# A change to a kernel

A Trainium2 kernel in Tile for eight cores. Each change is traced through the code before it is run; then its result is given, and at the end why.

## The inputs

From the reference program:

~~~python
kernel_name = 'mk_vit_tower_d1_tok_img1024_r4_5ddfb6'
~~~

The reference program's inputs, by name, type and shape, before any split over the cores:

~~~text
x: bfloat16 [128, 3, 224, 224]
L0_tok_W: bfloat16 [256, 768]
L0_tok_b: bfloat16 [256]
L0_attn_w_lqkv: bfloat16 [128, 384]
L0_attn_b_lqkv: bfloat16 [384]
L0_attn_w_gqkv: bfloat16 [128, 384]
L0_attn_b_gqkv: bfloat16 [384]
L0_attn_w_comp: bfloat16 [1024, 256]
L0_attn_b_comp: bfloat16 [256]
L0_attn_w_lproj: bfloat16 [128, 128]
L0_attn_b_lproj: bfloat16 [128]
L0_attn_w_gproj: bfloat16 [128, 128]
L0_attn_b_gproj: bfloat16 [128]
L0_attn_w_gate: bfloat16 [256, 2]
L0_attn_b_gate: bfloat16 [2]
L0_ffn_w_gate: bfloat16 [1024, 256]
L0_ffn_w_up: bfloat16 [1024, 256]
L0_ffn_w_down: bfloat16 [256, 1024]
~~~

## The kernel

This version passes the check below.

~~~python
import numpy as np
import ml_dtypes
import concourse.bass as bass
from concourse import mybir
from concourse.libnrt import (
    PhysicalAddress,
    get_dma_mask_from_physical,
    logical_to_physical_core_id,
)
F32 = mybir.dt.float32
BF16 = mybir.dt.bfloat16
FP16 = mybir.dt.float16
ACT = mybir.ActivationFunctionType
OP = mybir.AluOpType
AX = mybir.AxisListType.X
NIMG = 16
NTOK = 3136
NT = 25
BIG = -1.0e30
MAGIC = 1536.0
EPS_LN = 1e-5
def input_shard_spec():
    return {"x": (("core_a", "core_b", "hbm"), None, None, None)}
BOUNDS = {"l": (0, 32, 64, 96, 128, 160, 192, 193, 194, 195, 196), "g": (0, 25, 49, 74, 98, 123, 147, 172, 196)}
SELW = 240
SPLIT = {"l": (96, 128), "g": (98, 98)}
def _consts():
    n = np.arange(196)
    q, k = n[:, None], n[None, :]
    sel = np.zeros((128, SELW), np.float32)
    for g in range(4):
        for i in range(32):
            sel[32 * g + i, 104 + i] = 1.0
    bparts, boff = [sel], SELW
    kl = np.zeros((128, 128), np.float32)
    for g in range(4):
        for r in range(11):
            kl[r, 32 * g + 16 + r] = 1.0
    vm = np.ones((128, 4), np.float32)
    vm[0:60, 1] = 0.0
    hparts = [np.eye(128, dtype=np.float32), kl, vm]
    info = {}
    for name in ("l", "g"):
        bounds = BOUNDS[name]
        nblk = len(bounds) - 1
        blk = np.searchsorted(np.array(bounds), n, side="right") - 1
        qr = np.zeros((128, 196), np.float32)
        for i in range(nblk):
            qr[1 + i] = blk == i
        qr[32] = 1.0
        if name == "l":
            M = k > q
            BM = blk[None, :] > blk[:, None]
        else:
            img = n // 49
            diff = img[None, :] != img[:, None]
            M = diff | (k > q)
            BM = diff | (blk[None, :] > blk[:, None])
        kr = np.zeros((128, 196), np.float32)
        kr[0] = 1.0
        for i in range(nblk):
            kr[1 + i] = np.where(BM[bounds[i]], -30000.0, 0.0)
        hparts += [qr, kr]
        R = M & ~BM
        strips = []
        for swap in range(2):
            lst = []
            cut = bounds.index(SPLIT[name][swap])
            for rng in (range(0, cut), range(cut, nblk)):
                ent = []
                for b in rng:
                    lo, hi = bounds[b], bounds[b + 1]
                    if hi - lo == 1:
                        continue
                    blkm = R[lo:hi, lo:hi]
                    assert R[lo:hi].sum() == blkm.sum()
                    a = np.zeros((32, hi - lo), np.float32)
                    a[:hi - lo] = np.where(blkm.T if swap else blkm, BIG, 0.0)
                    bparts.append(np.tile(np.concatenate([a, a], axis=1), (4, 1)))
                    ent.append((lo, hi, boff))
                    boff += 2 * (hi - lo)
                lst.append(ent)
            strips.append(lst)
        info[name] = strips
    cb = np.concatenate(bparts, axis=1).astype(ml_dtypes.bfloat16)
    ch = np.concatenate(hparts, axis=1).astype(np.float16)
    return cb, ch, info
def kernel(tc, ins, outs):
    from contextlib import ExitStack
    with ExitStack() as es:
        _body(tc, ins, outs, es)
def _body(tc, ins, outs, es):
    from contextlib import ExitStack
    nc = tc.nc
    x = ins["x"]
    out = outs[0][:, :, :].rearrange("b n c -> (b n) c")
    V, S, G, P = nc.vector, nc.scalar, nc.gpsimd, nc.tensor
    pid = nc.sync.partition_id()
    cb, ch, minfo = _consts()
    cbd = nc.inline_tensor(cb, name="kconstb")
    chd = nc.inline_tensor(ch, name="kconsth")
    const = es.enter_context(tc.tile_pool(name="const", bufs=1))
    work = es.enter_context(tc.tile_pool(name="work", bufs=2))
    small = es.enter_context(tc.tile_pool(name="small", bufs=4))
    sc = es.enter_context(tc.tile_pool(name="sc", bufs=3, space=bass.MemoryType.PSUM))
    mm = es.enter_context(tc.tile_pool(name="mm", bufs=2, space=bass.MemoryType.PSUM))
    def mmt(dt=F32, n=512):
        return mm.tile([128, n], dt, name="mmt", tag="mm")
    def sct():
        return sc.tile([128, 2, 512], F32, name="sct", tag="sc")
    ctb = const.tile([128, cb.shape[1]], BF16, name="ctb")
    cth = const.tile([128, ch.shape[1]], FP16, name="cth")
    wraw = const.tile([128, 2, 768], BF16, name="wraw")
    nc.sync.dma_start(out=wraw[:], in_=ins["L0_tok_W"][:, :].rearrange("(n p) d -> p n d", p=128))
    nc.sync.dma_start(out=cth[:], in_=chd[:, :])
    sel = ctb[:, 0:SELW]
    ident16 = cth[:, 0:128]
    kl = cth[:, 128:256]
    qrow = {"l": cth[:, 260:456], "g": cth[:, 652:848]}
    krow = {"l": cth[:, 456:652], "g": cth[:, 848:1044]}
    vmask = const.tile([128, 2], F32, name="vmask")
    V.tensor_copy(out=vmask[:], in_=cth[:, 256:258])
    identb = const.tile([128, 128], BF16, name="identb")
    V.tensor_copy(out=identb[:], in_=ident16)
    ones = const.tile([128, 128], BF16, name="ones")
    V.memset(ones[:], 1.0)
    ones16 = const.tile([128, 128], FP16, name="ones16")
    V.memset(ones16[:], 1.0)
    onesf = const.tile([128, 128], F32, name="onesf")
    V.memset(onesf[:], 1.0)
    mhalf = const.tile([128, 4], F32, name="mhalf")
    V.memset(mhalf[:], -0.5)
    h = const.tile([128, NT, 256], F32, name="h")
    xT = const.tile([128, 2, NTOK], FP16, name="xT")
    OT = const.tile([128, NTOK], FP16, name="OT")
    OgT = const.tile([128, NTOK], FP16, name="OgT")
    segs = [(4 * k, min(4 * k + 4, NT)) for k in range(7)]
    SEGROWS = 20
    xes = ExitStack()
    xpool = xes.enter_context(tc.tile_pool(name="xpool", bufs=1))
    wtok = xpool.tile([128, 16, 256], BF16, name="wtok")
    NXB = 3
    xbufs = [xpool.tile([128, SEGROWS * 224], BF16, name=f"xs{k}") for k in range(NXB)]
    btok = small.tile([128, 2], BF16, name="btok")
    nc.sync.dma_start(out=btok[:], in_=ins["L0_tok_b"][:].rearrange("(n p) -> p n", p=128))
    def fill(k, p0, eng):
        t = xbufs[k]
        if eng is G:
            G.memset(t[p0:p0 + 32, :], 1.0)
        else:
            V.memset(t[p0:p0 + 32, :], 0.0)
            V.memset(t[p0:p0 + 32, :].rearrange("p (t j) -> p t j", j=16)[:, :, 0:1], 1.0)
    fill(0, 32, V)
    fill(0, 96, G)
    stg = xpool.tile([128, 8, 2, 2, 64], BF16, name="stg")
    G.memset(stg[:, :, :, :, 48:64], 0.0)
    def load_seg(s):
        t0, t1 = segs[s]
        xs = xbufs[s % NXB]
        base = []
        for half in range(2):
            a0, a1 = t0 + 2 * half, min(t0 + 2 * half + 2, t1)
            if a0 >= a1:
                continue
            r0, r1 = 128 * a0 // 14, -(-min(128 * a1, NTOK) // 14)
            base.append(14 * r0)
            r = r0
            while r < r1:
                b, nh = divmod(r, 14)
                e = min(r1, (b + 1) * 14)
                n = e - r
                for c in range(3):
                    src = x[b, c, :, :].rearrange("(nh i) w -> i nh w", i=16)[:, nh:nh + n, :]
                    d0 = (r - r0) * 224
                    p0 = 64 * half + 16 * c
                    nc.sync.dma_start(out=xs[p0:p0 + 16, d0:d0 + n * 224].rearrange("p (r w) -> p r w", w=224), in_=src)
                r = e
        return xs, base
    loads = {0: load_seg(0)}
    nc.sync.dma_start(out=ctb[:], in_=cbd[:, :])
    def prep_tok():
        for hf in range(2):
            for dup in range(2):
                for n in range(2):
                    src = wraw[:, n, :].rearrange("p (c j) -> p j c", j=16)[:, 8 * hf:8 * hf + 8, :]
                    V.tensor_copy(out=stg[:, :, n, dup, 0:48], in_=src)
            for dup in range(2):
                if hf == 0:
                    V.tensor_copy(out=stg[:, 0, :, dup, 48], in_=btok[:])
                else:
                    V.memset(stg[:, 0, :, dup, 48:49], 0.0)
            for j4 in range(2 * hf, 2 * hf + 2):
                ps = mmt(BF16, 1024)
                for jj in range(4):
                    for n in range(2):
                        P.transpose(ps[:, jj * 256 + n * 128:jj * 256 + n * 128 + 128], stg[:, 4 * (j4 % 2) + jj, n, :, :].rearrange("p s c -> p (s c)"), identb[:])
                psv = ps[:, :].rearrange("p (j o) -> p j o", j=4)
                S.copy(out=wtok[0:64, 4 * j4:4 * j4 + 4, :], in_=psv[0:64])
                V.tensor_copy(out=wtok[64:128, 4 * j4:4 * j4 + 4, :], in_=psv[64:128])
        fill(1, 32, V)
        fill(1, 96, G)
        fill(2, 32, V)
        fill(2, 96, G)
    def rstd_of(mv, nb, np_):
        rs = small.tile([128, 4], F32, name="rs")
        ve = small.tile([128, 4], F32, name="ve")
        G.tensor_scalar_add(ve[:np_, :nb], mv[:np_, :nb, 1], EPS_LN)
        G.tensor_tensor(out=rs[:np_, :nb], in0=ve[:np_, :nb], in1=mhalf[:np_, :nb], op=OP.pow)
        ng = small.tile([128, 4], F32, name="ng")
        G.tensor_scalar_mul(ng[:np_, :nb], mv[:np_, :nb, 0], -1.0)
        nm = small.tile([128, 4], F32, name="nm")
        G.tensor_tensor(out=nm[:np_, :nb], in0=ng[:np_, :nb], in1=rs[:np_, :nb], op=OP.mult)
        return rs, nm
    def tokw(i):
        return min(128, NTOK - 128 * i)
    seg_done = [False] * 7
    def seg_job(s):
        t0, t1 = segs[s]
        xs, base = loads[s]
        mv = small.tile([128, 4, 2], F32, name="mv1")
        ps = sct()
        nb = t1 - t0
        for q in range(min(2, nb)):
            for j in range(16):
                for half in range(2):
                    i = t0 + 2 * half + q
                    if i >= t1:
                        continue
                    w = tokw(i)
                    kk = 64
                    off = 16 * (128 * i - base[half])
                    p0 = 64 * half
                    lhs = xs[p0:p0 + kk, off:off + 16 * w].rearrange("p (t j) -> p t j", j=16)[:, :, j]
                    P.matmul(ps[:w, half, q * 256:(q + 1) * 256], lhs, wtok[p0:p0 + kk, j, :], start=(j == 0), stop=(j == 15))
                if j % 4 == 3 and j < 15:
                    yield
            if q == 0:
                yield
        yield
        if s + NXB < 7:
            loads[s + NXB] = load_seg(s + NXB)
        w0 = tokw(t0)
        for i in range(t0, t1):
            q, half = (i - t0) % 2, (i - t0) // 2
            st = small.tile([128, 6], F32, name="st")
            V.bn_stats(out=st[:w0, :], in_=ps[:w0, half, q * 256:(q + 1) * 256])
            V.bn_aggr(out=mv[:w0, i - t0, :], in_=st[:w0, :])
        if nb == 4:
            S.copy(out=h[:, t0:t1, :].rearrange("p (a q) c -> p a (q c)", a=2), in_=ps[:])
        else:
            S.copy(out=h[:w0, t0, :], in_=ps[:w0, 0, 0:256])
        rs, nm = rstd_of(mv, nb, w0)
        xns = []
        for i in range(t0, t1):
            w = tokw(i)
            xn = work.tile([128, 256], FP16, name="xn1", bufs=8)
            G.tensor_scalar(out=xn[:w, :], in0=h[:w, i, :], scalar1=rs[:w, i - t0:i - t0 + 1], scalar2=nm[:w, i - t0:i - t0 + 1], op0=OP.mult, op1=OP.add)
            xns.append(xn)
        for _ in range(8):
            yield
        pst = mmt(FP16, 1024)
        psv = pst[:].rearrange("p (c k) -> p c k", c=2)
        tot = 0
        for i in range(t0, t1):
            w = tokw(i)
            xn = xns[i - t0]
            for c in range(2):
                P.transpose(psv[:, c, tot:tot + w], xn[:w, c * 128:(c + 1) * 128], ident16[:w, :w])
            tot += w
        S.copy(out=xT[:, :, 128 * t0:128 * t0 + tot], in_=psv[:, :, :tot])
        seg_done[s] = True
        yield
    prep_tok()
    for s in range(1, NXB):
        loads[s] = load_seg(s)
    def attn_weights(wname, bname, tag):
        raw = const.tile([128, 384], BF16, name="raw" + tag)
        nc.sync.dma_start(out=raw[:], in_=ins[wname][:, :])
        wq = const.tile([128, 256], BF16, name="wq" + tag)
        wk = const.tile([128, 256], BF16, name="wk" + tag)
        V.memset(wq[:], 0.0)
        V.memset(wk[:], 0.0)
        v8 = lambda t: t.rearrange("p (h d) -> p h d", d=16)
        p8 = lambda t: t.rearrange("p (h d) -> p h d", d=32)[:, :, 0:16]
        V.tensor_scalar_mul(p8(wq[:]), v8(raw[:, 0:128]), 0.25)
        V.tensor_copy(out=p8(wk[:]), in_=v8(raw[:, 128:256]))
        br = const.tile([1, 384], BF16, name="br" + tag)
        nc.sync.dma_start(out=br[:], in_=ins[bname][:].unsqueeze(0))
        row = const.tile([1, 256], BF16, name="brow" + tag)
        V.memset(row[:], 0.0)
        V.tensor_scalar_mul(p8(row[:]), v8(br[:, 0:128]), 0.25)
        ps = mmt()
        P.matmul(ps[:, 0:1], br[:, 256:384], ones[0:1, 0:1], start=True, stop=True)
        bias = const.tile([128, 1], F32, name="bias" + tag)
        V.tensor_copy(out=bias[:], in_=ps[:, 0:1])
        klq = const.tile([128, 2, 128], FP16, name="klq" + tag)
        for t in range(2):
            V.tensor_copy(out=klq[:, t, :], in_=kl)
            V.tensor_copy(out=klq[32:33, t, :], in_=row[:, t * 128:(t + 1) * 128])
        return dict(wq=wq, wk=wk, wv=raw[:, 256:384], bv=bias[:, 0:1], klq=klq, qr=qrow[tag], kr=krow[tag], strips=minfo[tag])
    wl = attn_weights("L0_attn_w_lqkv", "L0_attn_b_lqkv", "l")
    wg_ = attn_weights("L0_attn_w_gqkv", "L0_attn_b_gqkv", "g")
    wcomp = const.tile([128, 8, 128], BF16, name="wcomp")
    nc.sync.dma_start(out=wcomp[:], in_=ins["L0_attn_w_comp"][:, 128:256].rearrange("(n p) c -> p n c", p=128))
    bcr = const.tile([1, 128], BF16, name="bcr")
    nc.sync.dma_start(out=bcr[:], in_=ins["L0_attn_b_comp"][128:256].unsqueeze(0))
    ps = mmt()
    P.matmul(ps[:, 0:1], bcr[:], ones[0:1, 0:1], start=True, stop=True)
    bcomp = const.tile([128, 1], F32, name="bcomp")
    V.tensor_copy(out=bcomp[:], in_=ps[:, 0:1])
    wgb = const.tile([128, 256, 2], BF16, name="wgb")
    nc.sync.dma_start(out=wgb[:], in_=ins["L0_attn_w_gate"][:, :].unsqueeze(0).to_broadcast([128, 256, 2]))
    wgd = const.tile([128, 256], F32, name="wgd")
    V.tensor_sub(out=wgd[:], in0=wgb[:, :, 0], in1=wgb[:, :, 1])
    bgb = const.tile([128, 2], BF16, name="bgb")
    nc.sync.dma_start(out=bgb[:], in_=ins["L0_attn_b_gate"][:].unsqueeze(0).to_broadcast([128, 2]))
    hbg = const.tile([128, 1], F32, name="hbg")
    V.tensor_sub(out=hbg[:], in0=bgb[:, 0:1], in1=bgb[:, 1:2])
    V.tensor_scalar_mul(hbg[:], hbg[:], 0.5)
    bm = const.tile([128, 257], FP16, name="bm")
    V.memset(bm[:], 0.0)
    brow = const.tile([1, 257], F32, name="browp")
    dlc = const.tile([1, 2], F32, name="dlc")
    def proj_weights(k, wname, bname, tag):
        wst = work.tile([128, 128], BF16, name="wst", bufs=1)
        nc.sync.dma_start(out=wst[:], in_=ins[wname][:, :])
        wp = const.tile([128, 129], FP16, name="wp" + tag)
        o0, fc = (1, 0) if k else (0, 128)
        wd = wgd[:, k * 128:(k + 1) * 128]
        V.tensor_copy(out=wp[:, o0:o0 + 128], in_=wst[:])
        tmp = work.tile([128, 128], F32, name="foldtmp")
        V.tensor_tensor(out=tmp[:], in0=wst[:], in1=wd, op=OP.mult)
        fs = small.tile([128, 1], F32, name="fs")
        V.tensor_reduce(out=fs[:], in_=tmp[:], axis=AX, op=OP.add)
        V.tensor_copy(out=wp[:, fc:fc + 1], in_=fs[:])
        bp = const.tile([1, 128], BF16, name="bp" + tag)
        nc.sync.dma_start(out=bp[:], in_=ins[bname][:].unsqueeze(0))
        V.tensor_copy(out=brow[:, k * 128:k * 128 + 128], in_=bp[:])
        tmp2 = work.tile([1, 128], F32, name="foldtmp2")
        V.tensor_tensor(out=tmp2[:], in0=bp[:], in1=wd[0:1, :], op=OP.mult)
        V.tensor_reduce(out=dlc[:, k:k + 1], in_=tmp2[:], axis=AX, op=OP.add)
        return wp
    wpl = proj_weights(0, "L0_attn_w_lproj", "L0_attn_b_lproj", "l")
    wpg = proj_weights(1, "L0_attn_w_gproj", "L0_attn_b_gproj", "g")
    V.tensor_tensor(out=brow[:, 256:257], in0=dlc[:, 0:1], in1=dlc[:, 1:2], op=OP.add)
    V.tensor_copy(out=bm[0:1, :], in_=brow[:])
    V.tensor_tensor(out=bm[32:33, :], in0=brow[:], in1=bm[0:1, :], op=OP.subtract)
    warmrow = const.tile([128, 512], BF16, name="warmrow")
    G.memset(warmrow[:], 0.0)
    TILE0 = (0, 68)
    vaugs = {"l": [], "g": []}
    pts_ = {"l": [], "g": []}
    mscs = []
    for kind, nbuf in (("l", 5), ("g", 2)):
        for b in range(nbuf):
            va = const.tile([128, 2, 8, 17], FP16, name=f"vaug{kind}{b}")
            G.memset(va[:], 1.0)
            if kind == "l":
                V.tensor_scalar_mul(va[:, 1, :, 16], va[:, 1, :, 16], vmask[:, 1:2])
            vaugs[kind].append(va)
    for kind, nbuf in (("l", 2), ("g", 1)):
        for b in range(nbuf):
            p0 = const.tile([128, 4, 2, 196], FP16, name=f"pt0{kind}{b}")
            p1 = const.tile([128, 4, 2, 128], FP16, name=f"pt1{kind}{b}")
            G.memset(p0[:], 1.0)
            G.memset(p1[:], 0.0 if kind == "l" else 1.0)
            pts_[kind].append((p0, p1))
    for b in range(3):
        mc = const.tile([128, 2, 2, 4, 32], FP16, name=f"msc{b}")
        G.memset(mc[:], 0.0)
        mscs.append(mc)
    pending = []
    def score_tile(lhs, rhs, r0, c0, ncol, strips, hp, post):
        sps = sct()
        mms = []
        first = True
        for lo, hi, off in strips:
            for gi in range(2):
                r = slice(32 * (2 * hp + gi), 32 * (2 * hp + gi) + 32)
                view = sps[:, gi, 0:2 * ncol].rearrange("p (t k) -> p t k", t=2)
                msk = ctb[r, off:off + 2 * (hi - lo)].rearrange("p (t k) -> p t k", t=2)
                mms.append((view[:, :, lo - c0:hi - c0], sel[r, 104 - (lo - r0):104 - (lo - r0) + 128], msk, first, False))
            first = False
        for t in range(2):
            for gi in range(2):
                r = slice(32 * (2 * hp + gi), 32 * (2 * hp + gi) + 32)
                mms.append((sps[:, gi, t * ncol:(t + 1) * ncol], lhs[r, t, r0:r0 + 128], rhs[r, t, c0:c0 + ncol], False, t == 1))
        pending.append((mms, lambda: post(sps)))
    def flush():
        k = 0
        while any(k < len(m) for m, _ in pending):
            for m, _ in pending:
                for o, l, r, st, sp in m[k:k + 2]:
                    P.matmul(o, l, r, start=st, stop=sp, skip_group_check=True)
            k += 2
        for _, post in pending:
            post()
        pending.clear()
    unit_done = {}
    def warm(ps, n):
        if n:
            P.matmul(ps[:, 0:n], identb[:], warmrow[:, 0:n], start=True, stop=True, skip_group_check=True)
    def unit_job(idx, key, src, w, OTd):
        glob = key[0] == "g"
        kd = key[0]
        kn_ = sum(u[0] == kd for u in units[:idx])
        va, msc = vaugs[kd][kn_ % len(vaugs[kd])], mscs[idx % 3]
        ptb = pts_[kd][kn_ % len(pts_[kd])]
        if glob:
            src = src()
        qps = mmt()
        warm(qps, 512)
        for t in range(2):
            P.matmul(qps[:, t * 196:(t + 1) * 196], w["wq"][:, t * 128:(t + 1) * 128], src, start=True, stop=False)
            P.matmul(qps[:, t * 196:(t + 1) * 196], w["klq"][:, t, :], w["qr"], start=False, stop=True)
        q0 = work.tile([128, 2, 196], FP16, name="q0", bufs=4)
        S.copy(out=q0[:], in_=qps[:, 0:392].rearrange("p (t n) -> p t n", t=2))
        kps = mmt()
        for t in range(2):
            P.matmul(kps[:, t * 196:(t + 1) * 196], w["wk"][:, t * 128:(t + 1) * 128], src, start=True, stop=False)
            P.matmul(kps[:, t * 196:(t + 1) * 196], kl, w["kr"], start=False, stop=True)
        kT = work.tile([128, 2, 196], FP16, name="kT", bufs=5)
        S.copy(out=kT[:], in_=kps[:, 0:392].rearrange("p (t n) -> p t n", t=2))
        yield
        yield
        vps = mmt()
        for ki in range(2):
            P.matmul(vps[:, ki * 128:(ki + 1) * 128], src[:, TILE0[ki]:TILE0[ki] + 128], w["wv"], start=True, stop=True)
        vv = vps[:, 0:256].rearrange("p (k h d) -> p k h d", k=2, d=16)
        if glob:
            S.copy(out=va[:, :, :, 0:16], in_=vv)
        else:
            S.copy(out=va[:, 0, :, 0:16], in_=vv[:, 0])
            S.activation(out=va[:, 1, :, 0:16], in_=vv[:, 1], func=ACT.Copy, scale=vmask[:, 1:2])
        yield
        yield
        sq, split = SPLIT[kd]
        for qi in range(2):
            ko, kn = (98 * qi, 98) if glob else (0, (sq, 196)[qi])
            for hp in range(2):
                hs = 1 - hp
                def rowmax(sps, qi=qi, hs=hs, kn=kn):
                    V.tensor_reduce(
                        out=msc[:, qi, :, 2 * hs:2 * hs + 2, 16].rearrange("p t g -> p g t"),
                        in_=sps[:, :, 0:2 * kn].rearrange("p g (t k) -> p g t k", t=2),
                        axis=AX, op=OP.max, negate=True)
                score_tile(q0, kT, TILE0[qi], ko, kn, w["strips"][0][qi], hs, rowmax)
                yield
        yield
        yield
        mps = mmt()
        warm(mps, 512)
        P.matmul(mps[:, 0:392], ident16, q0[:].rearrange("p t n -> p (t n)"), start=True, stop=False, skip_group_check=True)
        for qi in range(2):
            for t in range(2):
                m0, m1 = ((0, sq), (sq, 196))[qi]
                P.matmul(mps[:, t * 196 + m0:t * 196 + m1], msc[:, qi, t, :, :].rearrange("p g d -> p (g d)"), ident16[:, m0 - TILE0[qi]:m1 - TILE0[qi]], start=False, stop=True, skip_group_check=True)
        qa = work.tile([128, 2, 196], FP16, name="qa", bufs=3)
        S.copy(out=qa[:], in_=mps[:, 0:392].rearrange("p (t n) -> p t n", t=2))
        yield
        yield
        for ki in range(2):
            qo, qn, po = ((0, split if glob else 196, 0), (split, 196 - split, split - 68))[ki]
            for hp in range(2):
                def expo(sps, ki=ki, hp=hp, po=po, qn=qn):
                    S.activation(out=ptb[ki][:, 2 * hp:2 * hp + 2, :, po:po + qn], in_=sps[:, :, 0:2 * qn].rearrange("p g (t k) -> p g t k", t=2), func=ACT.Exp)
                score_tile(kT, qa, TILE0[ki], qo, qn, w["strips"][1][ki], hp, expo)
                yield
        yield
        pv = mmt()
        first = True
        for qi in range(2):
            for ki in range(qi + 1):
                if glob and ki != qi:
                    continue
                p0 = TILE0[qi] if ki == 0 else 0
                for hd in range(8):
                    t, g = hd // 4, hd % 4
                    P.matmul(pv[:, qi * 136 + hd * 17:qi * 136 + hd * 17 + 17], ptb[ki][:, g, t, p0:p0 + 128], va[:, ki, hd, :], start=first, stop=True, skip_group_check=True)
                    first = False
        on = work.tile([128, 16, 16], FP16, name="on")
        rc = small.tile([128, 16], F32, name="rc")
        pvv = pv[:, 0:272].rearrange("p (h d) -> p h d", d=17)
        V.reciprocal(out=rc[:], in_=pvv[:, :, 16])
        V.tensor_tensor(out=on[:], in0=pvv[:, :, 0:16], in1=rc[:].unsqueeze(2).to_broadcast([128, 16, 16]), op=OP.mult)
        yield
        yield
        ops = mmt()
        for qi in range(2):
            a0, a1 = ((0, split), (split - 68, 128))[qi]
            P.matmul(ops[:, TILE0[qi] + a0:TILE0[qi] + a1], on[:, 8 * qi:8 * qi + 8, :].rearrange("p h d -> p (h d)"), ident16[:, a0:a1], start=True, stop=True)
        if not glob:
            S.activation(out=OTd, in_=ops[:, 0:196], func=ACT.Identity, bias=w["bv"])
        else:
            S.activation(out=OTd.rearrange("p (k r) -> p k r", r=4), in_=ops[:, 0:196].unsqueeze(2).to_broadcast([128, 196, 4]), func=ACT.Identity, bias=w["bv"])
        for _ in range(2):
            yield
        unit_done[key] = True
        yield
    sw = const.tile([128, 3], F32, name="sw")
    scl = const.tile([128, NT, 2], F32, name="scl")
    wgT = const.tile([128, 2, 1024], BF16, name="wgT")
    wuT = const.tile([128, 2, 1024], BF16, name="wuT")
    wdT = const.tile([128, 8, 256], BF16, name="wdT")
    fspec = [("L0_ffn_w_gate", 256, 1024, wgT), ("L0_ffn_w_up", 256, 1024, wuT), ("L0_ffn_w_down", 1024, 256, wdT)]
    fraws = []
    def ffn_loads():
        for name, kin, kout, dst in fspec[len(fraws):len(fraws) + 2]:
            nr = kout // 128
            raw = work.tile([128, 2048], BF16, name="fraw", bufs=2)
            nc.sync.dma_start(out=raw[:].rearrange("p (n f) -> p n f", n=nr), in_=ins[name][:, :].rearrange("(n p) f -> p n f", p=128))
            fraws.append(raw)
    def ffn_weight_job():
        for k, (name, kin, kout, dst) in enumerate(fspec):
            nr = kout // 128
            nf = kin // 128
            raw = fraws[k]
            asum = small.tile([128, 2], F32, name="asum")
            for hf in range(2):
                V.tensor_reduce(out=asum[:, hf:hf + 1], in_=raw[:, hf * 1024:(hf + 1) * 1024], axis=AX, op=OP.add, apply_absolute_value=True)
                yield
            ps = mmt()
            P.matmul(ps[:, 0:2], onesf[:], asum[:], start=True, stop=True)
            tot = small.tile([128, 1], F32, name="atot")
            V.tensor_reduce(out=tot[:], in_=ps[:, 0:2], axis=AX, op=OP.add)
            V.tensor_scalar(out=sw[:, k:k + 1], in0=tot[:], scalar1=1.0 / (kin * kout), scalar2=1e-5, op0=OP.mult, op1=OP.max)
            inv = small.tile([128, 1], F32, name="winv")
            V.reciprocal(out=inv[:], in_=sw[:, k:k + 1])
            V.tensor_scalar_mul(sw[:, k:k + 1], sw[:, k:k + 1], 1.0 / 127.0)
            q = work.tile([128, 2048], FP16, name="fq", bufs=1)
            V.tensor_scalar(out=q[:], in0=raw[:], scalar1=inv[:], scalar2=MAGIC, op0=OP.mult, op1=OP.add)
            yield
            V.tensor_scalar(out=q[:], in0=q[:], scalar1=MAGIC + 1.0, scalar2=MAGIC - 1.0, op0=OP.min, op1=OP.max)
            yield
            if k == 0:
                ffn_loads()
            qv = q[:].rearrange("p (n f) -> p n f", n=nr)
            nn = min(8, nr)
            fw = 8 // nn
            for f0 in range(0, nf, fw):
                pt = mmt(FP16, 1024)
                for ff in range(fw):
                    for n in range(nn):
                        P.transpose(pt[:, (ff * nn + n) * 128:(ff * nn + n + 1) * 128], qv[:, n, (f0 + ff) * 128:(f0 + ff + 1) * 128], ident16)
                    if ff % 2 == 1 or nn == 8:
                        yield
                S.activation(out=dst[:, f0:f0 + fw, :], in_=pt[:, :].rearrange("p (f o) -> p f o", f=fw), func=ACT.Copy, bias=-MAGIC)
                yield
    xes2 = {}
    def late_pool():
        if not xes2:
            xes.close()
            late = es.enter_context(tc.tile_pool(name="late", bufs=2, reuse_waits="tile"))
            xes2["late"] = late
            xes2["osb"] = late.tile([128, NT, 256], BF16, name="osb", bufs=1)
        return xes2["late"]
    xqT = const.tile([128, 2, NTOK], BF16, name="xqT")
    batches = [list(range(4 * k, min(4 * k + 4, NT))) for k in range(7)]
    def project_job(bi):
        batch = batches[bi]
        nb = len(batch)
        i0 = batch[0]
        w = tokw(i0)
        pg = mmt()
        pp = sct()
        for i in batch:
            k = i - i0
            tl = slice(128 * i, 128 * i + w)
            P.matmul(pg[:w, k:k + 1], ones16[:, :w], bm[:, 256:257], start=(k == 0), stop=False, skip_group_check=True)
            P.matmul(pg[:w, k:k + 1], OT[:, tl], wpl[:, 128:129], start=False, stop=False, skip_group_check=True)
            P.matmul(pg[:w, k:k + 1], OgT[:, tl], wpg[:, 0:1], start=False, stop=True, skip_group_check=True)
        for i in batch:
            k = i - i0
            tl = slice(128 * i, 128 * i + w)
            o = pp[:w, k // 2, (k % 2) * 256:(k % 2) * 256 + 256]
            P.matmul(o, ones16[:, :w], bm[:, 0:256], start=(k % 2 == 0), stop=False, skip_group_check=True)
            P.matmul(o[:, 0:128], OT[:, tl], wpl[:, 0:128], start=False, stop=False, skip_group_check=True)
            P.matmul(o[:, 128:256], OgT[:, tl], wpg[:, 1:129], start=False, stop=True, skip_group_check=True)
        yield
        th = small.tile([128, 4], F32, name="th")
        S.activation(out=th[:w, :nb], in_=pg[:w, 0:nb], func=ACT.Tanh, scale=0.5, bias=hbg[:w, :])
        g = small.tile([128, 4, 2], F32, name="gates")
        V.tensor_scalar(out=g[:w, :nb, 0], in0=th[:w, :nb], scalar1=0.5, scalar2=0.5, op0=OP.mult, op1=OP.add)
        V.tensor_scalar(out=g[:w, :nb, 1], in0=th[:w, :nb], scalar1=-0.5, scalar2=0.5, op0=OP.mult, op1=OP.add)
        gp = work.tile([128, 4, 2, 128], F32, name="gp", bufs=2)
        V.tensor_tensor(out=gp[:w, :nb, :, :], in0=pp[:w, :, :].rearrange("p a (b c d) -> p (a b) c d", b=2, c=2)[:, :nb], in1=g[:w, :nb, :].unsqueeze(3).to_broadcast([w, nb, 2, 128]), op=OP.mult)
        for k in range(nb):
            G.tensor_tensor(out=h[:w, i0 + k, :], in0=h[:w, i0 + k, :], in1=gp[:w, k, :, :].rearrange("p c d -> p (c d)"), op=OP.add)
        yield
        yield
        yield
        yield
        mv = small.tile([128, 4, 2], F32, name="mv2")
        for i in batch:
            st = small.tile([128, 6], F32, name="st")
            V.bn_stats(out=st[:w, :], in_=h[:w, i, :])
            V.bn_aggr(out=mv[:w, i - i0, :], in_=st[:w, :])
            yield
        rs, nm = rstd_of(mv, nb, w)
        xn = work.tile([128, 4, 256], F32, name="xn2", bufs=1)
        for i in batch:
            k = i - i0
            G.tensor_scalar(out=xn[:w, k, :], in0=h[:w, i, :], scalar1=rs[:w, k:k + 1], scalar2=nm[:w, k:k + 1], op0=OP.mult, op1=OP.add)
            yield
        yield
        mx = small.tile([128, 4], F32, name="mx")
        for k in range(nb):
            V.tensor_reduce(out=mx[:w, k:k + 1], in_=xn[:w, k, :], axis=AX, op=OP.max, apply_absolute_value=True)
        V.tensor_scalar_max(mx[:w, :nb], mx[:w, :nb], 1e-5)
        V.tensor_scalar_mul(scl[:w, i0:i0 + nb, 0], mx[:w, :nb], sw[:w, 0:1])
        V.tensor_scalar_mul(scl[:w, i0:i0 + nb, 1], mx[:w, :nb], sw[:w, 1:2])
        ra = small.tile([128, 4], F32, name="ra")
        V.reciprocal(out=ra[:w, :nb], in_=mx[:w, :nb])
        V.tensor_scalar_mul(ra[:w, :nb], ra[:w, :nb], 127.0)
        yield
        xqs = []
        for i in batch:
            k = i - i0
            xq = work.tile([128, 256], FP16, name="xq", bufs=8)
            G.tensor_scalar(out=xq[:w, :], in0=xn[:w, k, :], scalar1=ra[:w, k:k + 1], scalar2=MAGIC, op0=OP.mult, op1=OP.add)
            xqs.append(xq)
            yield
        yield
        yield
        ps = mmt(FP16, 1024)
        psv = ps[:].rearrange("p (c k) -> p c k", c=2)
        for k in range(nb):
            for c in range(2):
                P.transpose(psv[:, c, k * 128:k * 128 + w], xqs[k][:w, c * 128:(c + 1) * 128], ident16[:w, :w])
        tot = 128 * (nb - 1) + w
        S.activation(out=xqT[:, :, 128 * i0:128 * i0 + tot], in_=psv[:, :, :tot], func=ACT.Copy, bias=-MAGIC)
        yield
    cTs = {}
    def comp_job(gI):
        cps = mmt()
        n = 0
        for r in range(4):
            for c in range(2):
                rhs = xT[:, c, 784 * gI:784 * gI + 784].rearrange("p (t r) -> p t r", r=4)[:, :, r]
                P.matmul(cps[:, 0:196], wcomp[:, 2 * r + c, :], rhs, start=(n == 0), stop=(n == 7))
                n += 1
            if r == 1:
                yield
        cT = work.tile([128, 196], FP16, name="cT")
        S.activation(out=cT[:], in_=cps[:, 0:196], func=ACT.Identity, bias=bcomp[:])
        cTs[gI] = cT
        yield
    units = []
    for gI, at in enumerate((2, 1, 0, 0)):
        grp = [("l", b) for b in range(max(2, 4 * gI), 4 * gI + 4)]
        units += grp[:at] + [("g", gI)] + grp[at:]
    units += [("l", 0), ("l", 1)]
    porder = [1, 2, 3, 4, 5, 6, 0]
    forder = [1, 2, 3, 4, 5, 0, 6]
    def tokens_ready(n):
        return all(seg_done[s] for s in range(7) if 512 * s < n)
    ffn_loads()
    jobs = [seg_job(0)]
    wjob = False
    nseg, nunit, nproj = 1, 0, 0
    USTART = 0
    slot = 0
    last_seg, last_unit, last_proj = 0, -4, -99
    ms = tc.manual_schedule(engines={mybir.EngineType.DVE, mybir.EngineType.PE})
    ms.__enter__()
    first_region = True
    while True:
        if nseg < 7 and slot - last_seg >= 8:
            jobs.append(seg_job(nseg))
            nseg += 1
            last_seg = slot
        if first_region and nseg >= 7 and all(seg_done):
            ms.__exit__(None, None, None)
            ms = tc.manual_schedule(engines={mybir.EngineType.DVE})
            ms.__enter__()
            first_region = False
        if nseg >= 5 and not wjob:
            jobs.append(ffn_weight_job())
            wjob = True
        if nunit < len(units) and slot - last_unit >= 4 and slot >= USTART:
            kind, k = units[nunit]
            need = 196 * (k + 1) if kind == "l" else 784 * (k + 1)
            if tokens_ready(need):
                if kind == "l":
                    jobs.append(unit_job(nunit, units[nunit], xT[:, 0, 196 * k:196 * k + 196], wl, OT[:, 196 * k:196 * k + 196]))
                    nxt = units[nunit + 1] if nunit + 1 < len(units) else ("l", 0)
                    if nxt[0] == "g" and tokens_ready(784 * (nxt[1] + 1)):
                        jobs.append(comp_job(nxt[1]))
                else:
                    if k not in cTs:
                        for _ in comp_job(k):
                            pass
                    jobs.append(unit_job(nunit, units[nunit], (lambda k=k: cTs[k][:]), wg_, OgT[:, 784 * k:784 * k + 784]))
                nunit += 1
                last_unit = slot
        if nproj < 7 and slot - last_proj >= (8 if nunit < len(units) else 2):
            bi = porder[nproj]
            a, n = 512 * bi, min(512 * (bi + 1), NTOK)
            if all(("l", b) in unit_done for b in range(16) if 196 * b < n and 196 * (b + 1) > a) and all(("g", gI) in unit_done for gI in range(4) if 784 * gI < n and 784 * (gI + 1) > a):
                jobs.append(project_job(bi))
                nproj += 1
                last_proj = slot
        if not jobs:
            if nunit == len(units) and nproj == 7:
                break
        for j in list(jobs):
            try:
                next(j)
            except StopIteration:
                jobs.remove(j)
        flush()
        slot += 1
    ms.__exit__(None, None, None)
    late = late_pool()
    osb = xes2["osb"]
    gath = nc.dram_tensor("gath", [8, NTOK, 256], BF16)
    def ffn(i):
        w = tokw(i)
        gu = late.tile([128, 1024], BF16, name="gu")
        for half in range(2):
            ps = sct()
            for k in range(2):
                lhs = xqT[:, k, 128 * i:128 * i + w]
                P.matmul(ps[:w, 0, :], lhs, wgT[:, k, half * 512:(half + 1) * 512], start=(k == 0), stop=(k == 1))
                P.matmul(ps[:w, 1, :], lhs, wuT[:, k, half * 512:(half + 1) * 512], start=(k == 0), stop=(k == 1))
            gt = late.tile([128, 512], BF16, name="gt")
            S.activation(out=gt[:w, :], in_=ps[:w, 0, :], func=ACT.Silu, scale=scl[:w, i, 0:1])
            V.scalar_tensor_tensor(out=gu[:w, half * 512:(half + 1) * 512], in0=ps[:w, 1, :], scalar=scl[:w, i, 1:2], in1=gt[:w, :], op0=OP.mult, op1=OP.mult)
        m = small.tile([128, 1], F32, name="m2")
        V.tensor_reduce(out=m[:w, :], in_=gu[:w, :], axis=AX, op=OP.max, apply_absolute_value=True)
        V.tensor_scalar_max(m[:w, :], m[:w, :], 1e-5)
        r = small.tile([128, 1], F32, name="r2")
        V.reciprocal(out=r[:w, :], in_=m[:w, :])
        V.tensor_scalar_mul(r[:w, :], r[:w, :], 127.0)
        sd = small.tile([128, 1], F32, name="sd")
        V.tensor_scalar_mul(sd[:w, :], m[:w, :], sw[:w, 2:3])
        q = late.tile([128, 1024], FP16, name="q2")
        G.tensor_scalar(out=q[:w, :], in0=gu[:w, :], scalar1=r[:w, :], scalar2=MAGIC, op0=OP.mult, op1=OP.add)
        tp = mmt(FP16, 1024)
        tpv = tp[:].rearrange("p (k n) -> p k n", k=8)
        for k in range(8):
            P.transpose(tpv[:, k, :w], q[:w, k * 128:(k + 1) * 128], ident16[:w, :w])
        qT = late.tile([128, 8, 128], BF16, name="qT")
        S.activation(out=qT[:, :, :w], in_=tpv[:, :, :w], func=ACT.Copy, bias=-MAGIC)
        dps = mmt()
        for k in range(8):
            P.matmul(dps[:w, 0:256], qT[:, k, :w], wdT[:, k, :], start=(k == 0), stop=(k == 7))
        V.scalar_tensor_tensor(out=osb[:w, i, :], in0=dps[:w, 0:256], scalar=sd[:w, :], in1=h[:w, i, :], op0=OP.mult, op1=OP.add)
    gview = gath[:, :, :]
    with tc.collective(replica_groups=[list(range(8))], shared_outs=[gview], sems=7) as cc:
        for fi, bi in enumerate(forder):
            batch = batches[bi]
            for i in batch:
                ffn(i)
            i0, nb = batch[0], len(batch)
            k0 = 128 * i0
            n = 128 * (nb - 1) + tokw(batch[-1])
            pp = min(n, 128)
            srcb = osb[:pp, i0:i0 + nb, :]
            nc.sync.dma_start(out=out[k0:k0 + n, :].rearrange("(t p) f -> p t f", p=pp), in_=srcb)
            for arm in tc.SwitchCoreId([mybir.EngineType.Pool], n=128):
                rank = arm.logical % 8
                me = logical_to_physical_core_id(arm.logical, arm.node_id_4, trn_type="TRN2")
                tgt = logical_to_physical_core_id(arm.logical - rank, arm.node_id_4, trn_type="TRN2")
                if rank == 0:
                    if fi == 0:
                        cc.wait_entry_barrier(synchronizes=[gview])
                    tot = 0
                    for r in range(1, 8):
                        pr = logical_to_physical_core_id(arm.logical + r, arm.node_id_4, trn_type="TRN2")
                        tot += bin(get_dma_mask_from_physical(pr, me)).count("1")
                    cc.wait_inc(cc.sems[bi], tot, acquire=[gview[:, k0:k0 + n, :]])
                else:
                    pa = PhysicalAddress.from_phys(tgt)
                    cc.remote_dma(
                        gview[rank, k0:k0 + n, :].rearrange("(t p) f -> p t f", p=pp), srcb,
                        remote_sem=cc.sems[bi], pid=pa.pnc, routing_id=pa.rid,
                        dma_engine_mask=get_dma_mask_from_physical(me, tgt))
            ov = out.rearrange("(r k) f -> r k f", r=8)
            with tc.If(pid == 0):
                nc.sync.dma_start(out=ov[1:8, k0:k0 + n, :], in_=gview[1:8, k0:k0 + n, :])
~~~

## The check

Each version is built for the chip and then run in the instruction-level simulator with its race detector on. The run must end, and the outputs must be finite and agree with the reference within bounds. A version can fail by a data race, a semaphore race, a deadlock, NaN or inf, wrong values, a read of memory that it has not written, or a refusal by the build. The simulator fills memory that was never written with NaN and refuses most reads of bytes that still belong to an earlier tile. Tile gives a tile its slot at its first write; tiles of one tag take their slots in the order in which the code first writes them, while other ready work may be reordered; a deadlock over slots is found when the kernel is built.

## Change 1, to the kernel above

~~~diff
--- before.py
+++ after.py
@@ -556,6 +556,7 @@
         return xes2["late"]
     xqT = const.tile([128, 2, NTOK], BF16, name="xqT")
     batches = [list(range(4 * k, min(4 * k + 4, NT))) for k in range(7)]
+    proj_done = set()
     def project_job(bi):
         batch = batches[bi]
         nb = len(batch)
@@ -629,6 +630,7 @@
                 P.transpose(psv[:, c, k * 128:k * 128 + w], xqs[k][:w, c * 128:(c + 1) * 128], ident16[:w, :w])
         tot = 128 * (nb - 1) + w
         S.activation(out=xqT[:, :, 128 * i0:128 * i0 + tot], in_=psv[:, :, :tot], func=ACT.Copy, bias=-MAGIC)
+        proj_done.add(bi)
         yield
     cTs = {}
     def comp_job(gI):
@@ -693,16 +695,13 @@
                     jobs.append(unit_job(nunit, units[nunit], (lambda k=k: cTs[k][:]), wg_, OgT[:, 784 * k:784 * k + 784]))
                 nunit += 1
                 last_unit = slot
-        if nproj < 7 and slot - last_proj >= (8 if nunit < len(units) else 2):
+        if nproj < 7 and slot - last_proj >= 10:
             bi = porder[nproj]
             a, n = 512 * bi, min(512 * (bi + 1), NTOK)
             if all(("l", b) in unit_done for b in range(16) if 196 * b < n and 196 * (b + 1) > a) and all(("g", gI) in unit_done for gI in range(4) if 784 * gI < n and 784 * (gI + 1) > a):
                 jobs.append(project_job(bi))
                 nproj += 1
                 last_proj = slot
-        if not jobs:
-            if nunit == len(units) and nproj == 7:
-                break
         for j in list(jobs):
             try:
                 next(j)
@@ -710,11 +709,14 @@
                 jobs.remove(j)
         flush()
         slot += 1
+        assert slot < 2000
+        if nunit == len(units) and slot >= last_unit + 16:
+            break
     ms.__exit__(None, None, None)
     late = late_pool()
     osb = xes2["osb"]
     gath = nc.dram_tensor("gath", [8, NTOK, 256], BF16)
-    def ffn(i):
+    def ffn_job(i):
         w = tokw(i)
         gu = late.tile([128, 1024], BF16, name="gu")
         for half in range(2):
@@ -726,6 +728,7 @@
             gt = late.tile([128, 512], BF16, name="gt")
             S.activation(out=gt[:w, :], in_=ps[:w, 0, :], func=ACT.Silu, scale=scl[:w, i, 0:1])
             V.scalar_tensor_tensor(out=gu[:w, half * 512:(half + 1) * 512], in0=ps[:w, 1, :], scalar=scl[:w, i, 1:2], in1=gt[:w, :], op0=OP.mult, op1=OP.mult)
+            yield
         m = small.tile([128, 1], F32, name="m2")
         V.tensor_reduce(out=m[:w, :], in_=gu[:w, :], axis=AX, op=OP.max, apply_absolute_value=True)
         V.tensor_scalar_max(m[:w, :], m[:w, :], 1e-5)
@@ -736,22 +739,26 @@
         V.tensor_scalar_mul(sd[:w, :], m[:w, :], sw[:w, 2:3])
         q = late.tile([128, 1024], FP16, name="q2")
         G.tensor_scalar(out=q[:w, :], in0=gu[:w, :], scalar1=r[:w, :], scalar2=MAGIC, op0=OP.mult, op1=OP.add)
+        yield
+        yield
         tp = mmt(FP16, 1024)
         tpv = tp[:].rearrange("p (k n) -> p k n", k=8)
         for k in range(8):
             P.transpose(tpv[:, k, :w], q[:w, k * 128:(k + 1) * 128], ident16[:w, :w])
         qT = late.tile([128, 8, 128], BF16, name="qT")
         S.activation(out=qT[:, :, :w], in_=tpv[:, :, :w], func=ACT.Copy, bias=-MAGIC)
+        yield
         dps = mmt()
         for k in range(8):
             P.matmul(dps[:w, 0:256], qT[:, k, :w], wdT[:, k, :], start=(k == 0), stop=(k == 7))
         V.scalar_tensor_tensor(out=osb[:w, i, :], in0=dps[:w, 0:256], scalar=sd[:w, :], in1=h[:w, i, :], op0=OP.mult, op1=OP.add)
+        ffn_done.add(i)
+        yield
+    ffn_done = set()
     gview = gath[:, :, :]
     with tc.collective(replica_groups=[list(range(8))], shared_outs=[gview], sems=7) as cc:
-        for fi, bi in enumerate(forder):
+        def send(fi, bi):
             batch = batches[bi]
-            for i in batch:
-                ffn(i)
             i0, nb = batch[0], len(batch)
             k0 = 128 * i0
             n = 128 * (nb - 1) + tokw(batch[-1])
@@ -779,3 +786,31 @@
             ov = out.rearrange("(r k) f -> r k f", r=8)
             with tc.If(pid == 0):
                 nc.sync.dma_start(out=ov[1:8, k0:k0 + n, :], in_=gview[1:8, k0:k0 + n, :])
+        tiles = [(fi, bi, i) for fi, bi in enumerate(forder) for i in batches[bi]]
+        nffn = nsent = 0
+        last_ffn = -9
+        while True:
+            if nproj < 7 and slot - last_proj >= 10:
+                bi = porder[nproj]
+                a, n = 512 * bi, min(512 * (bi + 1), NTOK)
+                if all(("l", b) in unit_done for b in range(16) if 196 * b < n and 196 * (b + 1) > a):
+                    jobs.append(project_job(bi))
+                    nproj += 1
+                    last_proj = slot
+            if nffn < len(tiles) and slot - last_ffn >= 3 and tiles[nffn][1] in proj_done:
+                jobs.append(ffn_job(tiles[nffn][2]))
+                nffn += 1
+                last_ffn = slot
+            for j in list(jobs):
+                try:
+                    next(j)
+                except StopIteration:
+                    jobs.remove(j)
+            flush()
+            while nsent < len(forder) and all(i in ffn_done for i in batches[forder[nsent]]):
+                send(nsent, forder[nsent])
+                nsent += 1
+            slot += 1
+            assert slot < 2000
+            if nsent == len(forder):
+                break
~~~

### Trace

1. Hunks in order.
 - (a) `proj_done = set()` is new and Python only.
 - (b) `proj_done.add(bi)` follows the `xqT` write.
 - (c) Project spacing goes from 8 or 2 to `slot - last_proj >= 10`. The break on empty `jobs` is removed.
 - (d) The first loop now ends at `slot >= last_unit + 16`, and `assert slot < 2000` is added. `ms.__exit__` and `late_pool()` now run with jobs in flight.
 - (e) `ffn` becomes the generator `ffn_job` with five yields. It uses late tags gu, gt, q2, qT, small tags m2, r2, sd, and PSUM tags sc and mm.
 - (f) `ffn_done` is added, and the send code becomes `send(fi, bi)`, using `cc.sems[bi]`, `osb`, `gview` and `out`.
 - (g) A second loop inside `tc.collective` drives projects, ffn tiles and sends.

2. Slots of the first loop. `seg_job` with four tiles sets `seg_done` on its 17th `next` (yields 3+1+3+1+8 = 16). Segments start at 0, 8, ..., 48, so seg1 ends in slot 24, seg3 in slot 40 and seg4 in slot 48. Seg6 has 13 yields and ends in slot 61. The unit order is l2, l3, g0, l4, g1, l5, l6, l7, g2, l8..l11, g3, l12..l15, l0, l1. They start at 25, 29, 33, 37, 41, 45, 49, 53, 57, 61..73, 77, 81..93, 97, 101. `unit_done` is set on `next` 22, so 21 slots after the start.

3. Can the first loop break with a segment alive, so that `xes.close()` frees `xs`, `wtok` or `stg` too early? The break comes when `slot` becomes 117 (101+16). Segments ended in slot 61. `ffn_weight_job` starts at slot 32, has roughly 26 yields and ends near slot 58. Nothing left in flight touches xpool. The break also falls after `next` 16 of unit l1, the last `score_tile`, and `flush()` ran in slot 116. `pending` is empty at the break, and the pv and output parts of l1 go on in the second loop.

4. Projects. bi1 needs l5 (done 66) and starts at 67. bi2 starts at 77. bi3 needs l10 (done 90) and starts at 91. bi4 needs l13 (done 106) and starts at 107. bi5 needs l15 (done 114), but spacing gives 117, which is the second loop. bi6 starts at 127. bi0 starts at 137.

5. The second loop drops the `("g", gI)` test. Can a project read `OgT` before it is written? g3 started at 77 and was done in slot 98, and g0 to g2 earlier. bi5, bi6 and bi0 all start after that. bi0 needs l0 and l1, which finish in slots 118 and 122, both before 137. `OT` and `OgT` are written in trace order before the reads, so the tracked dependencies hold.

6. Does an ffn tile read `xqT`, `scl` or `h` too early? The launch asks `tiles[nffn][1] in proj_done`. With four tiles, project reaches its `proj_done.add` on `next` 22. bi4 gets there in slot 128 and bi5 in 138. bi6 has one tile and takes 13 nexts, so slot 139. bi0 gets there in 158. Tiles follow `forder` 1,2,3,4,5,0,6 at 3-slot spacing: bi1 at 117..126, bi2 at 129..138, bi3 at 141..150, bi4 at 153..162, bi5 at 165..174, bi0 at 177..186, bi6 at 189. Every project is done first. `wdT`, `wgT`, `wuT` and `sw` were complete near slot 58.

7. Sends. `ffn_done.add(i)` is on `next` 6, so bi1's last tile finishes in slot 131 and the send follows. Further sends come in 143, 155, 167, 179, 191 and 194. `srcb` covers `osb[:pp, i0:i0+nb, :]`, all written by then. For bi6, `n` = 64 and `pp` = 64, as before. Each bi is sent once, so each `cc.sems[bi]` still has a single wait and one round of remote increments. `wait_entry_barrier` keeps `fi == 0`, which is `send(0, 1)`, ahead of every `wait_inc`.

8. Does rank 0's Pool wait inside `send` close a cycle, now that project work on Pool follows it? Pool on rank 0 waits for seven peers' chunk of bi. Peers reach their `remote_dma` through their own compute and wait for nothing rank 0 produces after its entry into the collective. The old `ffn` also had Pool work (`q2`) after each wait. It costs time but makes no cycle.

9. Slots of late tags (bufs=2). gu lives from `next` 1 to 3 and the following job starts 3 slots later. q2 lives from 3 to 5, and qT from 5 to 6. gt is consumed at once. sd lives from 3 to 6 with at most two alive, against bufs=4. The sct tile in each half is used up before the yield, and so are tp and dps. All are valid in plain code order.

10. PSUM held across yields: project's `pg` (mm) and `pp` (sc) from `next` 1 to 2. In the DVE-ordered region one unit scores and one exponentiates per slot, so two sct tiles are flushed between the write of `pp` and its read in the next slot. With `pp` that is three, which bufs=3 covers. Spacing 10 does not change this count. In the second loop only ffn tiles share the tag, and each is drained in order. mm has one short-lived tile beside `pg`.

11. xn2 has bufs=1, so do projects overlap on it? With four tiles it is written from `next` 10 and last read on `next` 19, nine slots after the first write. A full job ten slots later writes in the slot after that read. The short job bi6 is the exception: it writes on `next` 7, slot 133, while bi5's `xq` reads run through slots 132..135.

12. Does that exception deadlock? bi5's remaining Pool reads need only `ra` (DVE, slot 131) and xq slots. bi4's four xq tiles were consumed in slot 128, so 8 bufs suffice. Pool is under no manual schedule, so bi5's ready reads can go ahead of bi6's waiting write. A conditional between 133 and 135 might fix the order, since an If is scheduled as a unit, but the sends fall in 131 and 143. No conditional separates the write from the reads. The old tail spaced projects by 2 with the same single buffer, which overlapped more. This closes.

13. Leaving the manual schedule early: project matmuls into one bank use `start=(k == 0)` and rely on order. The Trainium skill's PSUM page says a first-matmul flag clears the bank's bits. These matmuls write one tile and TensorE writes land in issue order. The tile's dependency tracking orders same-tile accesses, and PE was already free after the first region. DVE becoming free moves only ready work.

14. Termination and names. The loop ends at `nsent == 7` in slot 194, below 2000. Only final yields of finished jobs remain. `ffn_done` is bound before the first call, and the locals `n`, `pp` and `i0` of `send` do not leak into the loop's `a, n`. No new tile, dtype or operand appears, and SBUF pools are the same size. The out DMA and the gview copy touch the same rows as before.

15. Weighing. The riskiest spot is the single `xn2` buffer as bi6 overtakes bi5 in slots 133..135. It is closed by Pool's free order. The next risk is the dropped g condition, closed by g3 finishing in slot 98. A pass is forecast, with residual doubt about slot allocation around conditionals.

Verdict before the run: it passes the check (chance of passing: 85 in 100).

### Result

The version passed the check.

## Why change 1 passed

A near version deadlocked:

~~~text
concourse.bass_interp.DeadlockException: Deadlock detected!
Tile xn2_5062 (needed by I-5063, InstTensorScalarPtr from kernel.py::604) is waiting for a slot of tag 'xn2' (without tag= or offset=, a tile's tag is its name) of pool 'work' (bufs=1); all of that tag's slots are held by xn2_4970.
Tile q2_5482 (needed by I-5483, InstTensorScalarPtr from kernel.py::741) is waiting for a slot of tag 'q2' (without tag= or offset=, a tile's tag is its name) of pool 'late' (bufs=2); all of that tag's slots are held by q2_5196, q2_5410.
[cut]
~~~

From that version to this one:

~~~diff
--- before.py
+++ after.py
@@ -696,5 +696,5 @@
                 nunit += 1
                 last_unit = slot
-        if nproj < 7 and slot - last_proj >= (8 if nunit < len(units) else 2):
+        if nproj < 7 and slot - last_proj >= 10:
             bi = porder[nproj]
             a, n = 512 * bi, min(512 * (bi + 1), NTOK)
@@ -791,9 +791,9 @@
         last_ffn = -9
         while True:
-            if nproj < 7 and slot - last_proj >= 6:
+            if nproj < 7 and slot - last_proj >= 10:
                 bi = porder[nproj]
                 a, n = 512 * bi, min(512 * (bi + 1), NTOK)
                 if all(("l", b) in unit_done for b in range(16) if 196 * b < n and 196 * (b + 1) > a):
-                    jobs.insert(0, project_job(bi))
+                    jobs.append(project_job(bi))
                     nproj += 1
                     last_proj = slot
~~~

The place most likely to break is `xn = work.tile([128, 4, 256], F32, name="xn2", bufs=1)` shared by overlapping projects. A conditional is scheduled as one unit and nothing interleaves with it (code/Tile rule).

Near version, recounted: bi5 starts at 115 and bi6 at 121. bi6 first writes xn2 in slot 127. bi5's four xq reads fall in 130..133. bi6's write needs the only slot. bi5 frees that slot only with reads that first-write its mx and xq tiles, and bi6, inserted at the head of `jobs`, has first-written its own mx in 129 and xq in 130, ahead of bi5's in the code. That matches "xn2_5062 ... held by xn2_4970". By this count these ids are bi6 and bi5. The waiting q2 tile is likely a follow-on.

Here `slot - last_proj >= 10` in both loops starts bi5 at 117 and bi6 at 127. bi6 writes in 133, bi5 reads in 132..135, and sends fall in 131 and 143. The overlap remains, but Pool may run bi5's ready reads first. bi0 writes from 146, after bi6's read in 136.

The original kernel overlapped xn2 too, and passed.

On a chip. No chip run of this version is shown, and a pass in the simulator leaves that open.

The trace in hindsight. Step 12 decided it: it found the remaining overlap in 133..135 and closed it because bi5's ready reads can go ahead of bi6's waiting write.

One step is false. Step 8 says "Pool on rank 0 waits for seven peers' chunk of bi" and "It costs time". By default `cc.wait_inc` executes nothing and holds no engine. This core's later accesses of the `acquire=` rows wait, here the copy out of `gview`. Its finding of no cycle still stands.

The slot counts in steps 2, 3, 6, 7 and 11 recount correctly. The pass settles step 15's doubt about slot allocation around conditionals for this version.

To carry over. When conditionals move in among interleaved generator jobs, list for each `bufs=1` tile the slots of the next job's first write and the previous job's last read. Check that no read still to come first-writes a tile of a tag that the next job, behind that write, has already first-written in the code: tiles of one tag take their slots in that order.
